# A change to a kernel

A Trainium2 kernel in raw Bass. Each change is traced through the code before it is run; then its result is given, and at the end why.

## The inputs

From the reference program:

~~~python
kernel_name = 'mk_seq_preln_d2_jaxref_r4_9aa738'
~~~

The reference program's inputs, by name, type and shape:

~~~text
L0_attn_x: float32 [4, 512, 512]
L0_attn_W_qkv: float32 [1536, 512]
L0_attn_W_o: float32 [512, 512]
L0_ffn_w1: float32 [1365, 512]
L0_ffn_w3: float32 [1365, 512]
L0_ffn_w2: float32 [512, 1365]
L1_attn_W_xproj: float32 [160, 512]
L1_attn_W_dt: float32 [512, 128]
L1_attn_b_dt: float32 [512]
L1_attn_A_log: float32 [512, 16]
L1_attn_D_param: float32 [512]
L1_ffn_ln1_w: float32 [512]
L1_ffn_ln2_w: float32 [512]
L1_ffn_kv_d_w: float32 [512, 128]
L1_ffn_q_d_w: float32 [512, 128]
L1_ffn_k_u_w: float32 [128, 256]
L1_ffn_v_u_w: float32 [128, 512]
L1_ffn_q_u_w: float32 [128, 256]
L1_ffn_rope_k_w: float32 [512, 256]
L1_ffn_rope_q_w: float32 [128, 256]
L1_ffn_o_w: float32 [512, 512]
L1_ffn_sh_gate: float32 [512, 256]
L1_ffn_sh_up: float32 [512, 256]
L1_ffn_sh_down: float32 [256, 512]
L1_ffn_r_gate: float32 [7, 512, 256]
L1_ffn_r_up: float32 [7, 512, 256]
L1_ffn_r_down: float32 [7, 256, 512]
L1_ffn_router_w: float32 [512, 7]
L1_ffn_router_b: float32 [7]
~~~

## The kernel

This version passes the check below. Parts that the changes do not touch are left out, as marked.

~~~python
from contextlib import ExitStack
import numpy as np
import concourse.bass as bass
from concourse import mybir
F32 = mybir.dt.float32
F32R = mybir.dt.float32r
BF16 = mybir.dt.bfloat16
U32 = mybir.dt.uint32
I32 = mybir.dt.int32
ALU = mybir.AluOpType
ACT = mybir.ActivationFunctionType
AX = mybir.AxisListType
P = 128
B, T, C = 4, 512, 512
NT = T // P
# ... lines 16 to 23 stand in the diff
RANK = 128
NR = 7
# ... lines 26 to 31 left out
TSIZE = 2 * NK * P + C
SCALE = HD ** -0.5
# ... lines 34 to 38 left out
for _name, _n in (("wo", NK * C), ("wx", NK * RANK), ("wbc", NK * 96), ("wdt", C), ("wkvd", NK * P),
                  ("wqd", NK * P), ("wq", C), ("wk", C // 2), ("wv", C), ("wkr", NK * C // 2),
                  ("wo1", NK * C), ("wr", NK * 8), ("ident", P), ("bdt", NK), ("dpar", NK),
                  ("alog", NK * NS), ("ln1", NK), ("ln2", NK), ("cos", NT * HD), ("sin", NT * HD),
                  ("cosd", NT * 2 * RD), ("sind", NT * 2 * RD), ("rb", 8), ("iota", 8),
                  ("ln2row", C), ("edges", OVER), ("first", 8), ("shift", 8), ("over", OVER)):
    PACK[_name] = (_at, _at + _n)
    _at += _n
# ... lines 47 to 88 stand in the diff
    KB = 1024
    base = 16512
    offs = {}
    def region(name, size):
        nonlocal base
        offs[name] = base
        base += size
    def at(name, shape, dtype, reg, off=0):
        return nc.alloc_sbuf_tensor_at(name, shape, dtype, offset=offs[reg] + off)
    region("pack", -(-NPACK * 4 // 32) * 32)
    region("packb", -(-NPACKB * 2 // 32) * 32)
# ... lines 100 to 106 stand in the diff
    assert base % 32 == 0
    pack = at("pack", [P, NPACK], F32, "pack")
    packb = at("packb", [P, NPACKB], BF16, "packb")
    ring = at("ring", [P, 3, ESIZE], F32, "ring")
    tern = at("tern", [P, 3, TSIZE], F32R, "tern")
    X = at("X", [P, NT, C], F32, "keep")
    ACC = at("ACC", [P, NT, C], F32, "keep", 8 * KB)
    XNX = [at(f"XNX{i}", [P, C], F32, *(("tern", (12 + 2 * i) * KB) if i < 3 else ("arena", 64 * KB))) for i in range(NT)]
# ... lines 115 to 121 stand in the diff
        so[0] += -(-int(np.prod(shape[1:])) * 4 // 32) * 32
        assert so[0] <= 5 * KB
        return t
    ST6 = small("ST6", [P, NT, 6])
    MV = small("MV", [P, NT, 2])
    RS = small("RS", [P, NT, 4])
    ST6X = small("ST6X", [P, NT, 6])
    MVX = small("MVX", [P, NT, 2])
    RSX = small("RSX", [P, NT, 2])
    HALF = small("HALF", [P, 32])
# ... lines 132 to 139 stand in the diff
    SPART = small("SPART", [P, 3, NM])
    SABS = small("SABS", [P, 3])
    THR = small("THR", [P, 8])
    PR = small("PR", [P, NT, 8])
# ... lines 144 to 149 left out
    OH = small("OH", [P, 2, NT, 8])
# ... lines 151 to 162 left out
    EBF = small("EBF", [P, OVER])
    EBI = small("EBI", [P, OVER], I32)
# ... lines 165 to 188 stand in the diff
    BG1 = at("BG1", [P, 2, T], F32, "arena", 20 * KB)
    BG = at("BG", [P, 2, T], F32, "arena", 24 * KB)
# ... lines 191 to 198 left out
    HC = at("HC", [P, 2, 2, T], F32, "tern")
# ... lines 200 to 229 left out
    wo1 = cst("wo1").rearrange("p (k n) -> p k n", k=NK)
# ... lines 231 to 238 left out
    ident = cst("ident")
# ... lines 240 to 244 left out
    identb, mask_q, lower, onesb = (packb[:, NS * P + n * P:NS * P + (n + 1) * P] for n in range(4))
    wqkv = ring[:, 0:2, :].rearrange("p s n -> p (s n)").rearrange("p (k n) -> p k n", k=NK)
    x_rows = x_in.rearrange("(b i p) c -> b p i c", b=B + 1, p=P)
    out_rows = out.rearrange("(b i p) c -> b p i c", b=B, p=P)
    A_PLACE = {0: (0, 0), 1: (1, 512), 3: (1, 896), 2: (2, 1024)}
    A_UNIT = [(0, 0, 512), (1, 512, 512), (2, 1024, 256)]
    with ExitStack() as ctx:
        ps = ctx.enter_context(nc.psum_tensor("ps", [P, 8, 512], F32))
        sems = []
        def sem(name):
            s = ctx.enter_context(nc.semaphore(name))
            sems.append(s.num)
            return s
# ... lines 258 to 268 left out
        stored = sem("stored")
# ... lines 270 to 284 left out
        n_base = sem("n_base")
# ... lines 286 to 288 left out
        y_base = sem("y_base")
        pool_step = sem("pool_step")
        t_full = sem("t_full")
        t_free = {"act": sem("t_free_act"), "dve": sem("t_free_dve")}
# ... lines 293 to 300 left out
        ss_ready = sem("ss_ready")
        rn_ready = sem("rn_ready")
# ... lines 303 to 310 stand in the diff
        a_sel = sem("a_sel")
# ... lines 312 to 314 left out
        recip_done = sem("recip_done")
        a_head = sem("a_head")
# ... lines 317 to 322 stand in the diff
        b_h1 = sem("b_h1")
# ... lines 324 to 347 left out
        c_ub = sem("c_ub")
# ... lines 349 to 355 stand in the diff
        c_xd = sem("c_xd")
# ... lines 357 to 369 left out
        e_comb = sem("e_comb")
# ... lines 371 to 382 left out
        m_ht = sem("m_ht")
# ... lines 384 to 395 stand in the diff
            if T_BEFORE[key]:
                t_emptied(pe, T_BEFORE[key])
            return T_BANK[key]
        def t_emptied(eng, key):
            eng.wait_ge(t_free[T_ENGINE[key]], T_COUNT[key])
        def pe_norm(pe, k, i):
            pe.wait_ge(n_xn, norm_count(k, i))
            bank = t_bank(pe, ("norm", k, i))
# ... lines 404 to 417 stand in the diff
                pe_project_tile(pe, wo, i)
            pe_norm(pe, 1, 0)
# ... lines 420 to 441 stand in the diff
                last = pe.matmul(ps[:, 2 + 3 * (i % 2) + part], XNT[:, k, tile(i)],
# ... lines 443 to 483 left out
        def pe_A_qk(pe, i):
            pe.wait_ge(qn_ready, i + 1)
            for z in range(2):
                bank = t_bank(pe, ("qk", i, z))
# ... lines 488 to 491 left out
        def heads_of(p):
            g, o = divmod(p, 2)
            return [(4 * g + r, slice(32 * r, 32 * r + 32)) for r in (o, o + 2)]
# ... lines 495 to 627 left out
        def pe_C_out(pe, experts):
            pe.wait_ge(c_y, 2 * NS - 3)
            pe.wait_ge(c_yt, 1)
            for i in range(NT):
                bank = t_bank(pe, ("y", i))
# ... lines 633 to 635 left out
            if experts:
                pe.wait_ge(c_hc, 2 * NS)
# ... lines 638 to 644 left out
        def pe_D(pe, experts):
# ... lines 646 to 654 left out
            for i in range(NT):
                if i >= 2:
                    pe.wait_ge(rope_parts, 3 * NT + 3 * (i - 1))
                    pe.wait_ge(p_copied, i - 1)
# ... lines 659 to 662 left out
                for k in range(NK):
                    last = pe.matmul(ps[:, b0 + 1, C // 2:C], XNT[:, k, tile(i)], wkr[:, k],
# ... lines 665 to 721 stand in the diff
                return (6 if m == 0 else 2) + n
# ... lines 723 to 754 left out
        def pe_counts(pe):
# ... lines 756 to 761 left out
            for j in range(NT):
                last = pe.matmul(ps[:, r_bank(), 64:72], onesb, MB[:, j], start=(j == 0), stop=(j == NT - 1),
                                 skip_group_check=True)
# ... lines 765 to 886 left out
        def v_stats(v, k, i, src):
            st, mv = (ST6X, MVX) if k == 0 else (ST6, MV)
            v.bn_stats(st[:, i], src).then_inc(n_stats, 1)
            v.wait_ge(n_stats, norm_count(k, i))
            v.bn_aggr(mv[:, i], st[:, i]).then_inc(n_aggr, 1)
        def v_normalize(v, k, i):
# ... lines 893 to 899 stand in the diff
                v.tensor_tensor(ACC[:, i], ACC[:, i], X[:, i], ALU.add).then_inc(y_base, 1)
                return
            if i >= 2:
                v.wait_ge(t_full, T_INDEX["norm", k, i - 2] + 1)
            elif k != 1:
                v.wait_ge(t_full, T_INDEX["norm", (k or NT) - 1, i + 2] + 1)
            if k == 0:
                v.tensor_scalar(XN[:, i % 2], XNX[i][:], MVX[:, i, 0:1], RSX[:, i, 1:2], ALU.subtract,
                                ALU.mult).then_inc(n_xn, 1)
                return
            r = RS[:, i, 3:4] if k == 3 else RS[:, i, 1:2]
            v.tensor_scalar(XN[:, i % 2], X[:, i], MV[:, i, 0:1], r, ALU.subtract, ALU.mult).then_inc(n_xn, 1)
        def v_evac_scaled(v, k, i, dst, w):
            v.wait_ge(t_full, T_INDEX["norm", k, i] + 1)
            v.tensor_tensor(dst[:, :, tile(i)],
# ... lines 915 to 941 stand in the diff
            v.transpose(TD[:], ps[:, odd]).then_inc(a_recip, 1)
            v.wait_ge(a_recip, 3 * p + 1)
            v.reciprocal(RDEN[:], TD[:].rearrange("p (k r) -> p k r", r=32)[:, :, 0]).then_inc(a_recip, 1)
# ... lines 945 to 947 left out
            v.transpose(RA[:].rearrange("p (k r) -> p k r", r=32),
                        RDEN[:].rearrange("p (k o) -> p k o", o=1).to_broadcast([P, 16, 32])).then_inc(a_recip, 1)
            v.wait_ge(a_recip, 3 * p + 3)
            for h, rows in heads_of(p):
                den = slice(rows.start + 32 - 64 * odd, rows.stop + 32 - 64 * odd)
                ins = v.tensor_tensor(AOT[rows, h // 4], ps[rows, odd], RA[den], ALU.mult)
            ins.then_inc(a_head, 1)
        def v_A(v, experts):
            for i in range(NT + 1):
                if i < NT:
# ... lines 958 to 968 left out
                    v.tensor_reduce(SS[:, i], SQ[:], AX.X, ALU.add).then_inc(ss_ready, 1)
# ... lines 970 to 1176 left out
        def v_combine(v, n):
            i, k = divmod(n, 2)
            v.wait_ge(moved[n], 32)
            if k:
                v.wait_ge(e_comb, n)
            v.scalar_tensor_tensor(ACC[:, i], gathered(n), WK[:, i, k:k + 1], ACC[:, i], ALU.mult,
                                   ALU.add).then_inc(e_comb, 1)
# ... lines 1184 to 1220 left out
        def v_C_end(v, experts):
# ... lines 1222 to 1224 left out
            for i in range(NT + 1):
                if i < NT:
                    v.wait_ge(t_full, T_INDEX["y", i] + 1)
                    v.tensor_tensor(X[:, i], X[:, i], ps[:, T_BANK["y", i]], ALU.add).then_inc(t_free["dve"], 1)
# ... lines 1229 to 1236 left out
        def v_D(v, experts):
            for i in range(NT):
                b0 = 2 + 3 * (i % 2)
                v.wait_ge(p_copied, i + 1)
                r = ps[:, b0:b0 + 2, C // 2:C].rearrange("p s (h d) -> p s h d", d=RD)
                if i:
                    v.wait_ge(qn_ready, NT + i)
                m1 = M1[:, :, 0:RD].rearrange("p (s h) d -> p s h d", s=2)
                m2 = M2[:, :, 0:RD].rearrange("p (s h) d -> p s h d", s=2)
                for s in range(2):
                    ins = v.tensor_tensor(m1[:, s], r[:, s], cos_d[:, i, s:s + 1, :].to_broadcast([P, NH, RD]),
                                          ALU.mult)
                ins.then_inc(rope_parts, 1)
                for z in range(2):
                    a, b = z * RD // 2, (1 - z) * RD // 2
                    for s in range(2):
                        ins = v.tensor_tensor(m2[:, s, :, a:a + RD // 2], r[:, s, :, b:b + RD // 2],
                                              sin_d[:, i, s:s + 1, a:a + RD // 2].to_broadcast([P, NH, RD // 2]),
                                              ALU.mult)
                    ins.then_inc(rope_parts, 1)
# ... lines 1257 to 1296 stand in the diff
                    v.wait_ge(y_base, i + 1)
                    v.tensor_tensor(ACC[:, i], ACC[:, i], ps[:, 2 + i], ALU.add).then_inc(x_added, 1)
                    v.wait_ge(x_added, 2 * NT + i + 1)
                    v_stats(v, 4, i, ACC[:, i])
                    v.wait_ge(n_aggr, norm_count(4, i))
                    v.scalar_tensor_tensor(RS[:, i, 0:1], MV[:, i, 0:1], MV[:, i, 0:1], MV[:, i, 1:2], ALU.mult,
# ... lines 1303 to 1308 stand in the diff
                step[0] += 1
                ins.then_inc(e_step, 1)
                v.wait_ge(e_step, step[0])
            v.wait_ge(e_logit, 1)
            lg = ps[:, r_bank(), 0:8 * NT].rearrange("p (i e) -> p i e", e=8)
            v.tensor_tensor(RT[:], lg, cst("rb").rearrange("p (o e) -> p o e", o=1).to_broadcast([P, NT, 8]),
# ... lines 1315 to 1317 left out
            for i in range(NT):
                ins = v.max(V8[:, i], PR[:, i])
            link(ins)
            for i in range(NT):
                ins = v.max_index(I8[:, i], V8[:, i], PR[:, i])
# ... lines 1323 to 1328 left out
            for k in range(2):
                ins = v.tensor_tensor(OH[:, k], iota, IF8[:, :, k:k + 1].to_broadcast([P, NT, 8]), ALU.is_equal)
# ... lines 1331 to 1334 left out
        def v_slots(v):
            step = [0]
# ... lines 1337 to 1351 left out
            v.tensor_tensor(CU[:], cum, row("first", [P, NT, 8], 1), ALU.add)
# ... lines 1353 to 1365 left out
        def s_copy_bank(s, key, dst):
            t_copy(s, s.copy, key, dst)
# ... lines 1368 to 1378 left out
        def s_A(s, experts):
# ... lines 1380 to 1395 left out
            for p in range(NP):
                for unit, (_, col, width) in enumerate(A_UNIT):
# ... lines 1398 to 1400 left out
                    s.activation(PT[:, p % 2, :, col:col + width], ps[:, 2 + 2 * unit:4 + 2 * unit, 0:width], ACT.Exp,
# ... lines 1402 to 1404 left out
        def s_rms(s, i):
            s.wait_ge(ss_ready, i + 1)
            s.activation(SS[:, i], SS[:, i], ACT.Sqrt, scale=1.0 / HD, bias=EPS[:]).then_inc(rn_ready, 1)
        def s_v(s, k, i):
# ... lines 1409 to 1415 stand in the diff
        def s_B(s, experts):
            for i in range(NT):
                key = ("norm", 1, i)
                s.wait_ge(t_full, T_INDEX[key] + 1)
                s.copy(XNH[:, :, tile(i)], ps[:, T_BANK[key]].rearrange("p (j t) -> p j t", j=NK)).then_inc(n_hi, 1)
            if not experts:
                s.wait_ge(thr_ready, 5)
            for m in range(NM):
# ... lines 1424 to 1430 left out
                s.copy(BGH[:, m % 2], BG[:, m % 2]).then_inc(b_hi, 1)
        def s_C_prep(s, experts):
# ... lines 1433 to 1435 left out
            for h in range(2):
                for i in (2 * h, 2 * h + 1):
                    s_copy_bank(s, ("norm", 2, i), XNT[:, :, tile(i)])
                half = slice(2 * P * h, 2 * P * (h + 1))
                s.wait_ge(c_dr, h + 1)
                s.copy(DR[:, half], ps[:, 5, half]).then_inc(c_drs, 1)
# ... lines 1442 to 1534 left out
        def s_C_end(s):
            for i in range(NT - 1):
                s.wait_ge(t_full, T_INDEX["norm", 3, i] + 1)
                for j in range(NK):
                    ins = s.activation(XNT[:, j, tile(i)], ps[:, T_BANK["norm", 3, i], tile(j)], ACT.Copy,
                                       scale=cst("ln1")[:, j:j + 1])
                ins.then_inc(t_free["act"], 1)
        def s_D(s, experts):
            s_C_end(s)
            s.wait_ge(lat_done, 1)
            s.copy(KVD[:], ps[:, 2]).then_inc(lat_copied, 1)
            s.wait_ge(lat_done, 2)
            s.copy(QD[:], ps[:, 3]).then_inc(lat_copied, 1)
            for i in range(NT):
                b0 = 2 + 3 * (i % 2)
                s.wait_ge(qk_done, NT + i + 1)
                qn = QN[:, i].rearrange("p (s h) d -> p s h d", s=2)
                for z, scale in enumerate((SCALE, 1.0)):
                    ins = s.activation(qn[:, z, :, 0:RD],
                                       ps[:, b0 + z, 0:C // 2].rearrange("p (h d) -> p h d", d=RD),
# ... lines 1555 to 1584 stand in the diff
                count[0] += 1
                ins.then_inc(pool_step, 1)
                p.wait_ge(pool_step, count[0])
            return link
        def p_rstd(p, link, k, i):
            p.wait_ge(n_aggr, norm_count(k, i))
            half = HALF[:, 0:1]
            if k == 0:
                link(p.tensor_scalar(RSX[:, i, 0:1], MVX[:, i, 1:2], LN_EPS, None, ALU.add))
                p.tensor_tensor(RSX[:, i, 1:2], RSX[:, i, 0:1], half, ALU.pow).then_inc(n_rstd, 1)
                return
            var = MV[:, i, 1:2]
            r = [RS[:, i, j:j + 1] for j in range(4)]
            if k > 1:
                p.wait_ge(n_xn, norm_count(k - 1, i))
                if k == 4:
                    p.wait_ge(y_base, i + 1)
            if k == 4:
                p.wait_ge(n_square, i + 1)
                link(p.tensor_scalar(r[2], r[0], RMS_EPS, None, ALU.add))
                p.tensor_tensor(r[1], r[2], half, ALU.pow).then_inc(n_rstd, 1)
                return
            if k < 3:
                link(p.tensor_scalar(r[0], var, LN_EPS, None, ALU.add))
                p.tensor_tensor(r[1], r[0], half, ALU.pow).then_inc(n_rstd, 1)
                return
            link(p.tensor_scalar(r[2], var, 1.0 + RMS_EPS, LN_EPS * RMS_EPS, ALU.mult, ALU.add))
            p.tensor_tensor(r[3], r[2], half, ALU.pow).then_inc(n_rstd, 1)
# ... lines 1613 to 1632 stand in the diff
            for blocks in (square[:, 7::12], square[:, 0:21:4]):
                ins = p.affine_select(blocks, blocks, [[0, blocks.shape[1]], [1, P]], ALU.is_ge, 0.0, base=0, channel_multiplier=-1)
            ins.then_inc(a_sel, 1)
        def p_scatter(p):
            p.wait_ge(r_idx, 1)
            for i in range(NT):
                for k in range(2):
                    p.indirect_dma_start(xg, bass.IndirectOffsetOnAxis(ap=IDX[:, k, i:i + 1], axis=0), XS[:, i],
                                         None).then_inc(moved[2 * i + k], 16)
        def p_gather(p, n):
            i, k = divmod(n, 2)
            if n == 0:
                for j in range(2):
                    p.wait_ge(y_stored[j], 16 * (NB // 2))
            p.indirect_dma_start(gathered(n), None, yg,
                                 bass.IndirectOffsetOnAxis(ap=IDX[:, k, i:i + 1], axis=0)).then_inc(moved[n], 16)
        def xs_all_sent(eng):
            for n in range(2 * NT):
                eng.wait_ge(moved[n], 16)
# ... lines 1652 to 1669 left out
        def p_C(p, experts):
            p_split(p, experts)
            for u in range(2, 2 * NS - 1):
# ... lines 1673 to 1686 left out
                if u in (20, 22):
                    q = u // 2 - 10
                    y = Y[:, 2 * q:2 * q + 2]
# ... lines 1690 to 1710 stand in the diff
            with nc.Block() as block:
                @block.sync
                def _(sp):
                    sp.dma_start(pack[:, NLATE:], pack_in[:, NLATE:]).then_inc(const_loaded, 16)
                    for i in range(NT):
                        sp.dma_start(XNX[i][:], x_rows[0][:, i]).then_inc(x_loaded, 16)
# ... lines 1717 to 1719 left out
                def _(p):
# ... lines 1721 to 1731 left out
                def _(s):
                    s.wait_ge(const_loaded, 16)
                    s.activation(AN[:], cst("alog"), ACT.Exp).then_inc(an_exp, 1)
                    for i in range(NT):
                        s.wait_ge(t_full, i + 1)
                        s.copy(XNT[:, :, tile(i)], ps[:, i].rearrange("p (j t) -> p j t", j=NK))
                @block.tensor
                def _(pe):
# ... lines 1740 to 1746 left out
                def _(v):
# ... lines 1748 to 1898 left out
        def finish():
            crowded[0] = False
            with nc.Block() as block:
                @block.sync
                def _(sp):
# ... lines 1904 to 1919 left out
                    for i in range(NT):
                        sp.wait_ge(e_comb, 2 * (i + 1))
                        sp.dma_start(out_rows[B - 1][:, i], ACC[:, i]).then_inc(stored, 16)
                    sp.wait_ge(stored, 16 * NT)
                @block.tensor
                def _(pe):
                    pe_experts(pe)
                @block.vector
                def _(v):
                    v_experts(v)
                @block.scalar
                def _(s):
                    s_experts(s)
                @block.gpsimd
                def _(p):
                    p_scatter(p)
                    for n in range(2 * NT):
                        p_gather(p, n)
# ... lines 1938 to 1946 stand in the diff
def kernel(**inputs):
# ... lines 1948 to 1999 left out
    tern = np.zeros((NM, P, TSIZE), np.float32)
# ... lines 2001 to 2007 left out
    experts = np.zeros((NE, P, ESIZE), np.float32)
# ... lines 2009 to 2012 left out
        experts[e] = np.concatenate([*gu, channel_blocks(d)], 1)
# ... lines 2014 to 2021 left out
    xg = nc.dram_tensor("xg", (NB * P, C), F32, kind="Internal").ap()
# ... lines 2023 to 2027 left out
~~~

## The check

Each version is built for the chip and then run in the instruction-level simulator with its race detector on. The run must end, and the outputs must be finite and agree with the reference within bounds. A version can fail by a data race, a semaphore race, a deadlock, NaN or inf, wrong values, a read of memory that it has not written, or a refusal by the build. The simulator fills memory that was never written with NaN and refuses most reads of bytes that still belong to an earlier tile.

## Change 1, to the kernel above

~~~diff
--- before.py
+++ after.py
@@ -16,8 +16,6 @@
 NK = C // P
 NH, HD = 16, 32
 RD = HD // 2
-GH = 2
-NG = NH // GH
 HID = int(2 * C * 4 / 3)
 NM = -(-HID // P)
 NS = 16
@@ -47,42 +45,44 @@
 NPACK = _at
 NLATE = PACK["ident"][0]
 NPACKB = NS * P + 4 * P
-NU = NH * NT
 NP = NH // 2
-def stack_of(h, j):
-    r = NT + 2 * h + j
-    return divmod(r, NT) if r < NG * NT else None
-NEXT_AT = {52 + 3 * i: i for i in range(NT)}
+D_TILES = ((3,), (2, 0), (1,))
+NU = len(D_TILES) * NP
+DEPTH = 3
+NEXT_AT = {14 + 2 * i: i for i in range(NT)}
 NORM_SLOT = {k: n for n, k in enumerate((1, 2, 3, 0, 4))}
 def norm_count(k, i):
     return NT * NORM_SLOT[k] + i + 1
 def d_transposes():
     for i in range(NT):
-        yield ("stack", 1, 0, i), ("dve", "act")[i % 2]
-    for u in range(NU + 2):
-        h, i = divmod(u, NT)
-        if u < NU and i % 2 == 0 and stack_of(h, i // 2):
-            g, t = stack_of(h, i // 2)
-            yield ("stack", 1, g, t), ("dve", "act")[t % 2]
-        if u >= 2:
-            yield ("p", u - 2), ("dve", "act")[(u - 2) % NT >= 2]
-        if u in NEXT_AT:
-            yield ("norm", 0, NEXT_AT[u]), "act"
+        for z in range(2):
+            yield ("qkd", i, z), ("act", "dve")[z]
+    for k in range(DEPTH, NU + DEPTH):
+        for x in range(2):
+            yield ("p", k - DEPTH, x), ("dve", "act")[x]
+        if k in NEXT_AT:
+            yield ("norm", 0, NEXT_AT[k]), "act"
+def d_parts(k):
+    p, m = divmod(k, len(D_TILES))
+    for i in D_TILES[m]:
+        n = (i + 1) * P
+        col = 3 * P if i == 0 else 0
+        yield i, n, [(x, 2 + 2 * m + x, col) if m < 2 else (x, 6, x * n) for x in range(2)]
+def d_column(i, x):
+    return 2 * (3, 2, 0, 1).index(i) + x
 T_USES = ([(("qk", i, z), ("act", "dve")[z]) for i in range(NT) for z in range(2)]
           + [(("norm", 1, i), "dve") for i in range(NT)]
           + [(("norm", 2, i), "act") for i in range(NT)]
           + [(("y", i), "dve") for i in range(NT)]
           + [(("norm", 3, i), ("act", "dve")[i == NT - 1]) for i in range(NT)]
           + list(d_transposes())
-          + [(("heads", 1, i), "act") for i in range(NT)]
           + [(("norm", 4, i), "act") for i in range(NT)])
 T_INDEX = {key: n for n, (key, _) in enumerate(T_USES)}
 T_ENGINE = dict(T_USES)
 T_COUNT = {key: sum(e == eng for _, e in T_USES[:n + 1]) for n, (key, eng) in enumerate(T_USES)}
 T_BANK, T_BEFORE, _held = {}, {}, {}
 for _n, (_key, _) in enumerate(T_USES):
-    _banks = (0, 1, 5) if _key[0] == "p" or _key[:2] in (("stack", 1), ("norm", 0)) else (0, 1)
-    T_BANK[_key] = _banks[_n % len(_banks)]
+    T_BANK[_key] = _key[2] if _key[0] == "p" else _n % 2
     T_BEFORE[_key] = _held.get(T_BANK[_key])
     _held[T_BANK[_key]] = _key
 def build(nc, x_in, pack_in, packb_in, wqkv_in, tern_in, exp_in, tern_q, xg, yg, out):
@@ -100,7 +100,7 @@
     region("ring", 3 * ESIZE * 4)
     region("tern", 3 * TSIZE * 4)
     region("keep", 3 * 8 * KB + 4 * KB)
-    region("v1", NT * NH * 33 * 4)
+    region("v1", 8 * KB)
     region("small", 5 * KB)
     region("ones", P * 4)
     region("arena", 0)
@@ -115,7 +115,6 @@
     XET = at("XET", [P, NK, T], F32, "keep", 16 * KB)
     XN = at("XN", [P, 2, C], F32, "keep", 24 * KB)
     VA = at("VA", [P, NT, NP, 3, HD], F32, "tern")
-    V1 = at("V1", [P, NT, NH, 33], F32, "v1")
     so = [0]
     def small(name, shape, dtype=F32):
         t = at(name, shape, dtype, "small", so[0])
@@ -132,8 +131,9 @@
     EPS = small("EPS", [P, 1])
     SS = small("SS", [P, NT, 32])
     RN = small("RN", [P, NT, 32])
-    DN = small("DN", [P, 2, NT])
-    NMX = small("NMX", [P, 4])
+    NMX = small("NMX", [P, 2, 8])
+    DEN = small("DEN", [P, 2, 8])
+    RDN = small("RDN", [P, 2, 8])
     AN = small("AN", [P, NK * NS])
     AB = small("AB", [P, NK * NS])
     NBD = small("NBD", [P, NK])
@@ -165,24 +165,22 @@
     ONES = at("ONES", [P, P], F32, "ones")
     XNT = at("XNT", [P, NK, T], F32, "arena", 16 * KB)
     QN = at("QN", [P, NT, 32, HD], F32, "arena")
-    QKS = at("QKS", [P, 2, 2 * GH, T], F32R, "arena", 24 * KB)
-    STK = at("STK", [P, 4, 2 * GH, 4, HD], F32R, "arena", 40 * KB)
     QT = at("QT", [P, NK, T], F32, "arena", 24 * KB)
     KT = at("KT", [P, NK, T], F32, "arena", 32 * KB)
     PT = at("PT", [P, 2, 2, 3 * T], F32, "arena", 40 * KB)
     RA = at("RA", [P, T], F32, "arena", 8 * KB)
     TD = at("TD", [P, T], F32, "arena", 0)
     RDEN = at("RDEN", [P, 16], F32, "arena", 2 * KB)
-    AOD = at("AOD", [P, NT, C], F32, "tern")
+    VD = at("VD", [P, NT, C], F32, "tern")
     AOT = at("AOT", [P, NK, T], F32, "arena", 16 * KB)
-    AOTD = at("AOTD", [P, NK, T], F32, "arena", 24 * KB)
+    AOTD = at("AOTD", [P, NK, T], F32, "arena", 8 * KB)
     M1 = at("M1", [P, 32, HD], F32, "arena", 48 * KB)
     M2 = at("M2", [P, 32, HD], F32, "arena", 52 * KB)
     SQ = at("SQ", [P, 32, HD], F32, "arena", 56 * KB)
     KVD = at("KVD", [P, T], F32, "tern", 8 * KB)
     QD = at("QD", [P, T], F32, "tern", 10 * KB)
-    PD = at("PD", [P, 3, T], F32, "arena", 48 * KB)
-    PTD = at("PTD", [P, 3, T], F32, "arena", 54 * KB)
+    PD = (at("PD0", [P, 4, T], F32, "v1"), at("PD1", [P, T], F32, "tern", 8 * KB))
+    PTD = at("PTD", [P, 2, 20, P], F32, "arena", 40 * KB)
     XNH = at("XNH", [P, NK, T], F32R, "arena")
     XNL = at("XNL", [P, NK, T], F32R, "arena", 8 * KB)
     BTH = at("BTH", [P, 2, T], F32, "arena", 16 * KB)
@@ -303,8 +301,6 @@
         rn_recip = sem("rn_recip")
         p_copied = sem("p_copied")
         qn_ready = sem("qn_ready")
-        stack_hi = sem("stack_hi")
-        stack_ready = sem("stack_ready")
         a_scores = sem("a_scores")
         a_exp = sem("a_exp")
         a_pv = sem("a_pv")
@@ -317,6 +313,7 @@
         d_scores = sem("d_scores")
         d_max = sem("d_max")
         d_exp = sem("d_exp")
+        d_scaled = sem("d_scaled")
         d_pv = sem("d_pv")
         d_head = sem("d_head")
         proj_done = sem("proj_done")
@@ -349,7 +346,6 @@
         c_b = sem("c_b")
         c_rowC = sem("c_rowC")
         c_da = sem("c_da")
-        ones_set = sem("ones_set")
         c_scan = sem("c_scan")
         c_hc = sem("c_hc")
         c_y = sem("c_y")
@@ -384,12 +380,6 @@
         m_d = sem("m_d")
         m_y = sem("m_y")
         assert max(sems) - min(sems) == len(sems) - 1
-        HIGH = (slice(0, 2), slice(0, 4, 2))
-        LOW = (slice(2, 4), slice(1, 4, 2))
-        def stack_parts(g, i, z):
-            st = STK[:, i].rearrange("p (s h) a d -> p s h a d", s=2)[:, z]
-            qn = QN[:, i].rearrange("p (s h) (o d) -> p s h o d", s=2, o=1)[:, z, GH * g:GH * (g + 1)]
-            return st, qn.to_broadcast([P, GH, 2, HD])
         def tile(i):
             return slice(i * P, (i + 1) * P)
         def t_bank(pe, key):
@@ -404,14 +394,6 @@
             for j in range(NK):
                 last = pe.transpose(ps[:, bank, tile(j)], (XS[:, i] if k == 4 else XN[:, i % 2])[:, tile(j)], ident)
             last.then_inc(t_full, 1)
-        def pe_stack(pe, g, i):
-            pe.wait_ge(stack_ready, 2 * (NT * g + i + 1))
-            bank = t_bank(pe, ("stack", 1, g, i))
-            for j in range(2 * GH):
-                last = pe.transpose(ps[:, bank, tile(j)],
-                                    STK[:, i, j].rearrange("p a d -> p (a d)").bitcast(F32),
-                                    ident)
-            last.then_inc(t_full, 1)
         def pe_project_A(pe):
             pe.wait_ge(a_head, NP)
             for i in range(NT - 1):
@@ -420,22 +402,16 @@
             pe_project_tile(pe, wo, NT - 1)
             pe_norm(pe, 1, 1)
         def pe_project_D(pe):
-            for i in range(NT):
-                pe.wait_ge(d_head, NH)
-                bank = t_bank(pe, ("heads", 1, i))
-                for j in range(NK):
-                    last = pe.transpose(ps[:, bank, tile(j)], AOD[:, i, tile(j)], ident)
-                last.then_inc(t_full, 1)
-                if i > 0:
-                    t_emptied(pe, ("heads", 1, i - 1))
-                    pe_project_tile(pe, wo1, i - 1, AOTD)
-            pe_norm(pe, 4, 0)
-            t_emptied(pe, ("heads", 1, NT - 1))
-            pe_project_tile(pe, wo1, NT - 1, AOTD)
+            pe.wait_ge(d_head, NK)
+            for i in range(NT):
+                if i == NT - 1:
+                    pe_norm(pe, 4, 0)
+                pe.matmul(ps[:, 2 + i], AOTD[:, NK - 1, tile(i)], wo1[:, NK - 1], start=False, stop=True,
+                          skip_group_check=True).then_inc(proj_done, 1)
             pe_norm(pe, 4, 1)
-        def pe_project_tile(pe, w, i, heads=AOT):
+        def pe_project_tile(pe, w, i):
             for k in range(NK):
-                last = pe.matmul(ps[:, 2 + i], heads[:, k, tile(i)], w[:, k], start=(k == 0), stop=(k == NK - 1))
+                last = pe.matmul(ps[:, 2 + i], AOT[:, k, tile(i)], w[:, k], start=(k == 0), stop=(k == NK - 1))
             last.then_inc(proj_done, 1)
         def pe_A_qkv(pe, i, part):
             for k in range(NK):
@@ -665,57 +641,96 @@
                                      start=(k == 0), stop=(k == NK - 1))
                 last.then_inc(qk_done, 1)
                 pe.matmul(ps[:, b0 + 2], KVD[:, tile(i)], wv, start=True, stop=True).then_inc(v_done, 1)
+                if i >= 2:
+                    pe_D_qk(pe, i - 2)
+            pe_D_qk(pe, NT - 2)
+            pe_D_qk(pe, NT - 1)
             pe.wait_ge(v_copied, 2 * NT)
-            pe.wait_ge(ones_set, 1)
             pe.wait_ge(rope_parts, 6 * NT)
             pe.wait_ge(p_copied, NT)
-            for i in range(NT):
-                pe_stack(pe, 0, i)
-            for u in range(NU + 4):
-                if u < NU:
-                    h, i = divmod(u, NT)
-                    g, hh = divmod(h, GH)
-                    if i == 0:
-                        t_emptied(pe, ("stack", 1, g, NT - 2))
-                        t_emptied(pe, ("stack", 1, g, NT - 1))
-                    if u >= 3:
-                        pe.wait_ge(d_exp, u - 2)
-                    bank = 2 + u % 3
-                    pe.matmul(ps[:, bank, 0:(i + 1) * P], QKS[:, g % 2, hh, tile(i)],
-                              QKS[:, g % 2, GH + hh, 0:(i + 1) * P], start=True, stop=False, skip_group_check=True)
-                    pe.matmul(ps[:, bank, tile(i)], identb, mask_q, start=False, stop=True,
-                              skip_group_check=True).then_inc(d_scores, 1)
-                    if i % 2 == 0 and stack_of(h, i // 2):
-                        pe_stack(pe, *stack_of(h, i // 2))
-                if 2 <= u < NU + 2:
-                    v = u - 2
-                    pe.wait_ge(d_exp, v + 1)
-                    bank = t_bank(pe, ("p", v))
-                    for kt in range(v % NT + 1):
-                        last = pe.transpose(ps[:, bank, tile(kt)], PD[:, v % 3, tile(kt)], ident)
-                    last.then_inc(t_full, 1)
-                if u >= 4:
-                    v = u - 4
-                    h, i = divmod(v, NT)
-                    t_emptied(pe, ("p", v))
-                    if i == 0 and h >= 2:
-                        pe.wait_ge(d_head, h - 1)
-                    for kt in range(i + 1):
-                        last = pe.matmul(ps[:, 6 + h % 2, 33 * i:33 * i + 33], PTD[:, v % 3, tile(kt)],
-                                         V1[:, kt, h], start=(kt == 0), stop=(kt == i))
-                    last.then_inc(d_pv, 1)
-                if u in NEXT_AT:
-                    pe_norm(pe, 0, NEXT_AT[u])
+            for z in range(2):
+                t_emptied(pe, ("qkd", NT - 1, z))
+            for k in range(NU + DEPTH + 1):
+                if k < NU:
+                    pe_D_scores(pe, k)
+                if k >= 9 and k % 6 == 3:
+                    pe_D_pv(pe, k // 6 - 1)
+                if DEPTH <= k < NU + DEPTH:
+                    pe_D_turn(pe, k - DEPTH)
+                if k in NEXT_AT:
+                    pe_norm(pe, 0, NEXT_AT[k])
+                if k in (NU, NU + 1):
+                    pe_D_project(pe, (0, 1) if k == NU else (2, 3))
             pe_project_D(pe)
             for i in range(2, NT):
                 pe_norm(pe, 4, i)
-        def copy_p(eng, copy, v):
-            key = ("p", v)
+        def pe_D_qk(pe, i):
+            pe.wait_ge(qn_ready, NT + i + 1)
+            pe.wait_ge(p_copied, i + 1)
+            for z in range(2):
+                bank = t_bank(pe, ("qkd", i, z))
+                for g in range(NK):
+                    h = NH * z + 4 * g
+                    last = pe.transpose(ps[:, bank, tile(g)], QN[:, i, h:h + 4].rearrange("p h d -> p (h d)"), ident)
+                last.then_inc(t_full, 1)
+        def pe_D_scores(pe, k):
+            p = k // len(D_TILES)
+            if k >= len(D_TILES):
+                pe.wait_ge(d_exp, k - len(D_TILES) + 1)
+            for i, n, places in d_parts(k):
+                for (h, rows), (_, bank, col) in zip(heads_of(p), places):
+                    pe.matmul(ps[:, bank, col:col + n], QT[rows, h // 4, tile(i)], KT[rows, h // 4, 0:n],
+                              start=True, stop=False, skip_group_check=True)
+            for i, n, places in d_parts(k):
+                for _, bank, col in places:
+                    last = pe.matmul(ps[:, bank, col + n - P:col + n], identb, mask_q, start=False, stop=True,
+                                     skip_group_check=True)
+            last.then_inc(d_scores, 1)
+        def pe_D_turn(pe, k):
+            pe.wait_ge(d_scaled, k + 1)
+            for x in range(2):
+                bank = t_bank(pe, ("p", k, x))
+                for i, n, places in d_parts(k):
+                    at = 3 * P if i == 0 else 0
+                    for kt in range(i + 1):
+                        place = at + (i - kt if x else kt) * P
+                        last = pe.transpose(ps[:, bank, place:place + P], probs(places[x])[:, tile(kt)], ident)
+                last.then_inc(t_full, 1)
+        def pe_D_pv(pe, g):
+            for x in range(2):
+                t_emptied(pe, ("p", 6 * g + 5, x))
+            if g:
+                pe.wait_ge(d_head, g)
+            for kt in range(NT):
+                n = (NT - kt) * P
+                for r in range(4):
+                    first = 16 - 4 * kt if r // 2 else 5 * kt
+                    last = pe.matmul(ps[32 * r:32 * r + 32, 7, kt * P:T], VD[:, kt, (4 * g + r) * HD:(4 * g + r + 1) * HD],
+                                     PTD[:, r % 2].rearrange("p s q -> p (s q)")[:, first * P:first * P + n],
+                                     start=(kt == 0), stop=(kt == NT - 1), skip_group_check=True)
+            last.then_inc(d_pv, 1)
+        def pe_D_project(pe, tiles):
+            pe.wait_ge(d_head, NK - 1)
+            pe.wait_ge(d_exp, NU - 2 if tiles[0] == 0 else NU - 1)
+            for i in tiles:
+                for k in range(NK - 1):
+                    pe.matmul(ps[:, 2 + i], AOTD[:, k, tile(i)], wo1[:, k], start=(k == 0), stop=False,
+                              skip_group_check=True)
+        def probs(place):
+            _, bank, col = place
+            return (PD[1] if bank == 6 else PD[0][:, bank - 2])[:, col:]
+        def copy_p(eng, copy, k, x):
+            key = ("p", k, x)
+            p = k // len(D_TILES)
             eng.wait_ge(t_full, T_INDEX[key] + 1)
-            if v >= 3:
-                eng.wait_ge(d_pv, v - 2)
-            n = (v % NT + 1) * P
-            copy(PTD[:, v % 3, 0:n], ps[:, T_BANK[key], 0:n]).then_inc(t_free[T_ENGINE[key]], 1)
+            if p >= 2:
+                eng.wait_ge(d_pv, p // 2)
+            for i, n, places in d_parts(k):
+                at = 3 * P if i == 0 else 0
+                first, step = (16 - 4 * i, 5) if x else (i, 4)
+                ins = copy(PTD[:, p % 2, first:first + step * i + 1:step],
+                           ps[:, T_BANK[key], at:at + n].rearrange("p (m q) -> p m q", q=P))
+            ins.then_inc(t_free[T_ENGINE[key]], 1)
         crowded = [True]
         def e_bank(m, n):
             if crowded[0]:
@@ -893,7 +908,7 @@
             v.wait_ge(n_rstd, norm_count(k, i))
             v.wait_ge(n_aggr, norm_count(k, i))
             if k == 4:
-                v.wait_ge(d_pv, NU)
+                v.wait_ge(d_pv, NK)
                 v.scalar_tensor_tensor(XS[:, i], ACC[:, i], RS[:, i, 1:2], cst("ln2row"), ALU.mult,
                                        ALU.mult).then_inc(n_xn, 1)
                 v.wait_ge(n_xn, norm_count(k, i))
@@ -915,27 +930,9 @@
                             ps[:, T_BANK["norm", k, i]].rearrange("p (j t) -> p j t", j=NK),
                             w.rearrange("p (j t) -> p j t", t=1).to_broadcast([P, NK, P]),
                             ALU.mult).then_inc(t_free["dve"], 1)
-        def evac_stack(eng, copy, s, g, i):
-            key = ("stack", s, g, i)
-            eng.wait_ge(t_full, T_INDEX[key] + 1)
-            if g >= 2:
-                eng.wait_ge(d_scores, NT * GH * (g - 1))
-            copy(QKS[:, g % 2, :, tile(i)],
-                 ps[:, T_BANK[key]].rearrange("p (j t) -> p j t", j=2 * GH)).then_inc(t_free[T_ENGINE[key]], 1)
         def t_copy(eng, copy, key, dst):
             eng.wait_ge(t_full, T_INDEX[key] + 1)
             copy(dst, ps[:, T_BANK[key]].rearrange("p (j t) -> p j t", j=NK)).then_inc(t_free[T_ENGINE[key]], 1)
-        def v_evac_stack(v, s, g, i):
-            if T_ENGINE["stack", s, g, i] == "dve":
-                evac_stack(v, v.tensor_copy, s, g, i)
-        def v_head(v, h):
-            v.wait_ge(d_pv, NT * (h + 1))
-            o = ps[:, 6 + h % 2, 0:33 * NT].rearrange("p (i d) -> p i d", d=33)
-            v.reciprocal(DN[:, h % 2], o[:, :, 32]).then_inc(recip_done, 1)
-            v.wait_ge(recip_done, h + 1)
-            v.tensor_tensor(AOD[:, :, h * HD:(h + 1) * HD], o[:, :, 0:HD],
-                            DN[:, h % 2].rearrange("p (i d) -> p i d", d=1).to_broadcast([P, NT, HD]),
-                            ALU.mult).then_inc(d_head, 1)
         def v_A_pair(v, p):
             v.wait_ge(a_pv, p + 1)
             odd = p % 2
@@ -1257,40 +1254,36 @@
                 v.wait_ge(rope_parts, 3 * NT + 3 * (i + 1))
                 v.tensor_tensor(QN[:, i, :, RD:HD], M1[:, :, 0:RD], M2[:, :, 0:RD],
                                 ALU.add).then_inc(qn_ready, 1)
-            for i in range(NT):
-                v_evac_stack(v, 1, 0, i)
-            for u in range(NU + 4):
-                h, i = divmod(u, NT)
-                if u < NU:
-                    v.wait_ge(d_scores, u + 1)
-                    if u >= 4:
-                        v.wait_ge(d_exp, u - 3)
-                    v.tensor_reduce(NMX[:, u % 4:u % 4 + 1], ps[:, 2 + u % 3, 0:(i + 1) * P], AX.X, ALU.max,
-                                    negate=True).then_inc(d_max, 1)
-                    if i % 2 == 0 and stack_of(h, i // 2):
-                        v_evac_stack(v, 1, *stack_of(h, i // 2))
-                if 2 <= u < NU + 2 and T_ENGINE["p", u - 2] == "dve":
-                    copy_p(v, v.tensor_copy, u - 2)
-                if h >= 2 and i == 0:
-                    v_head(v, h - 2)
-                if experts and u >= 30 and u % 4 == 2 and u < 30 + 8 * NT:
-                    v_combine(v, (u - 30) // 4)
-                if u + 3 in NEXT_AT:
-                    i = NEXT_AT[u + 3]
+                if i >= 2:
+                    t_copy(v, v.tensor_copy, ("qkd", i - 2, 1), KT[:, :, tile(i - 2)])
+            for i in range(2, NT):
+                t_copy(v, v.tensor_copy, ("qkd", i, 1), KT[:, :, tile(i)])
+            for k in range(NU + DEPTH):
+                if k < NU:
+                    v_D_max(v, k)
+                if 1 <= k <= NU:
+                    v_D_recip(v, k - 1)
+                if k >= DEPTH:
+                    copy_p(v, v.tensor_copy, k - DEPTH, 0)
+                if experts and 3 <= k < 3 + 2 * NT:
+                    v_combine(v, k - 3)
+                if k + 3 in NEXT_AT:
+                    i = NEXT_AT[k + 3]
                     if i == 0:
                         v.wait_ge(x_loaded, 16 * NT)
                     v_stats(v, 0, i, XNX[i][:])
-                if u + 1 in NEXT_AT:
-                    if experts and u + 1 == min(NEXT_AT):
-                        v.wait_ge(e_comb, 6)
-                    v_normalize(v, 0, NEXT_AT[u + 1])
-            v_head(v, NH - 1)
-            if experts:
-                v.wait_ge(stored, 16)
-            v.wait_ge(n_base, NT)
-            for i in range(NT):
-                v.tensor_scalar(ACC[:, i], X[:, i], MV[:, i, 0:1], RS[:, i, 1:2], ALU.subtract,
-                                ALU.mult).then_inc(y_base, 1)
+                if k + 1 in NEXT_AT:
+                    if experts:
+                        v.wait_ge(e_comb, 2 * NT)
+                    v_normalize(v, 0, NEXT_AT[k + 1])
+                if NU - NT <= k < NU:
+                    i = k - (NU - NT)
+                    if i == 0:
+                        v.wait_ge(n_base, NT)
+                        if experts:
+                            v.wait_ge(stored, 16)
+                    v.tensor_scalar(ACC[:, i], X[:, i], MV[:, i, 0:1], RS[:, i, 1:2], ALU.subtract,
+                                    ALU.mult).then_inc(y_base, 1)
             for i in range(NT + 1):
                 if i < NT:
                     v.wait_ge(proj_done, NT + i + 1)
@@ -1303,6 +1296,21 @@
                                            ALU.add).then_inc(n_square, 1)
                 if i:
                     v_normalize(v, 4, i - 1)
+        def v_D_max(v, k):
+            v.wait_ge(d_scores, k + 1)
+            p, m = divmod(k, len(D_TILES))
+            for i, n, places in d_parts(k):
+                _, bank, col = places[0]
+                src = (ps[:, 6].rearrange("p (x n) -> p x n", x=2) if m == 2 else ps[:, bank:bank + 2, col:col + n])
+                c = d_column(i, 0)
+                ins = v.tensor_reduce(NMX[:, p % 2, c:c + 2], src, AX.X, ALU.max, negate=True)
+            ins.then_inc(d_max, 1)
+        def v_D_recip(v, k):
+            v.wait_ge(d_exp, k + 1)
+            p, m = divmod(k, len(D_TILES))
+            c = d_column(D_TILES[m][0], 0)
+            n = 2 * len(D_TILES[m])
+            v.reciprocal(RDN[:, p % 2, c:c + n], DEN[:, p % 2, c:c + n]).then_inc(recip_done, 1)
         def v_route(v):
             step = [0]
             def link(ins):
@@ -1409,7 +1417,7 @@
             s.wait_ge(v_done, NT * k + i + 1)
             v = ps[:, 4 + 3 * (i % 2)]
             if k:
-                ins = s.copy(V1[:, i, :, 0:HD], v.rearrange("p (h d) -> p h d", d=HD))
+                ins = s.copy(VD[:, i], v)
             else:
                 ins = s.copy(VA[:, i, :, 0::2], v.rearrange("p (h o d) -> p h o d", o=2, d=HD))
             ins.then_inc(v_copied, 1)
@@ -1555,30 +1563,37 @@
                                        ACT.Copy, scale=scale)
                 ins.then_inc(p_copied, 1)
                 s_v(s, 1, i)
-            for i in range(NT):
-                if T_ENGINE["stack", 1, 0, i] == "act":
-                    evac_stack(s, s.copy, 1, 0, i)
-            for u in range(NU + 2):
-                h, i = divmod(u, NT)
-                if u < NU:
-                    s.wait_ge(d_max, u + 1)
-                    if u >= 3:
-                        s.wait_ge(t_full, T_INDEX["p", u - 3] + 1)
-                    s.activation(PD[:, u % 3, 0:(i + 1) * P], ps[:, 2 + u % 3, 0:(i + 1) * P], ACT.Exp,
-                                 bias=NMX[:, u % 4:u % 4 + 1]).then_inc(d_exp, 1)
-                    if i % 2 == 0 and stack_of(h, i // 2) and T_ENGINE[("stack", 1, *stack_of(h, i // 2))] == "act":
-                        evac_stack(s, s.copy, 1, *stack_of(h, i // 2))
-                if u - 1 in NEXT_AT:
-                    i = NEXT_AT[u - 1]
+                if i >= 2:
+                    s_copy_bank(s, ("qkd", i - 2, 0), QT[:, :, tile(i - 2)])
+            for i in range(2, NT):
+                s_copy_bank(s, ("qkd", i, 0), QT[:, :, tile(i)])
+            for k in range(NU + DEPTH + 2):
+                if k < NU:
+                    s_D_exp(s, k)
+                if DEPTH <= k < NU + DEPTH:
+                    copy_p(s, s.copy, k - DEPTH, 1)
+                if k in NEXT_AT:
+                    i = NEXT_AT[k]
                     s_copy_bank(s, ("norm", 0, i), XNT[:, :, tile(i)])
-                if u >= 2 and T_ENGINE["p", u - 2] == "act":
-                    copy_p(s, s.copy, u - 2)
-            for i in range(NT):
-                s_copy_bank(s, ("heads", 1, i), AOTD[:, :, tile(i)])
+                if k >= 10 and k % 6 == 4:
+                    g = k // 6 - 1
+                    s.wait_ge(d_pv, g + 1)
+                    s.copy(AOTD[:, g], ps[:, 7]).then_inc(d_head, 1)
             if experts:
                 s.wait_ge(e_comb, 2 * NT)
             for i in range(NT):
                 s_copy_bank(s, ("norm", 4, i), XET[:, :, tile(i)])
+        def s_D_exp(s, k):
+            s.wait_ge(d_max, k + 1)
+            p = k // len(D_TILES)
+            if k >= DEPTH:
+                s.wait_ge(t_full, T_INDEX["p", k - DEPTH, 1] + 1)
+            for i, n, places in d_parts(k):
+                for x, bank, col in places:
+                    c = d_column(i, x)
+                    ins = s.activation(probs(places[x])[:, 0:n], ps[:, bank, col:col + n], ACT.Exp,
+                                       bias=NMX[:, p % 2, c:c + 1], accum_out=DEN[:, p % 2, c:c + 1])
+            ins.then_inc(d_exp, 1)
         def pool_steps(p):
             count = [0]
             def link(ins):
@@ -1613,20 +1628,17 @@
         def p_base(p, link, i):
             link(p.tensor_scalar(RS[:, i, 0:1], MV[:, i, 1:2], LN_EPS, None, ALU.add))
             p.tensor_tensor(RS[:, i, 1:2], RS[:, i, 0:1], HALF[:, 0:1], ALU.pow).then_inc(n_base, 1)
-        def p_stack(p, g, i):
-            if g == 0:
-                p.wait_ge(qn_ready, NT + i + 1)
-                p.wait_ge(p_copied, i + 1)
-            else:
-                p.wait_ge(t_full, T_INDEX["stack", 1, g - 1, i] + 1)
-            for z in range(2):
-                st, qn = stack_parts(g, i, z)
-                p.tensor_copy(st[:, :, HIGH[z]], qn).then_inc(stack_hi, 1)
-            p.wait_ge(stack_hi, 2 * (NT * g + i + 1))
-            for z in range(2):
-                st, qn = stack_parts(g, i, z)
-                p.tensor_tensor(st[:, :, LOW[z]], qn, st[:, :, HIGH[z]].bitcast(F32),
-                                ALU.subtract).then_inc(stack_ready, 1)
+        def p_D_scale(p, k):
+            p.wait_ge(recip_done, k + 1)
+            pair, m = divmod(k, len(D_TILES))
+            for i, n, places in d_parts(k):
+                _, bank, col = places[0]
+                both = (PD[1][:].rearrange("p (x n) -> p x n", x=2) if m == 2
+                        else PD[0][:, bank - 2:bank, col:col + n])
+                c = d_column(i, 0)
+                ins = p.tensor_tensor(both, both, RDN[:, pair % 2, c:c + 2].rearrange("p (x o) -> p x o", o=1)
+                                      .to_broadcast([P, 2, n]), ALU.mult)
+            ins.then_inc(d_scaled, 1)
         def p_A_select(p, n):
             p.wait_ge(a_exp, 3 * (n + 1))
             square = PT[:, n % 2].rearrange("p x (k q) -> p (x k) q", q=P)
@@ -1690,21 +1702,21 @@
                     p.wait_ge(c_xd, 2 * q + 2)
                     p.wait_ge(c_y, u - 1 - q)
                     p.tensor_tensor(y, y, XNT[:, 2 * q:2 * q + 2], ALU.add).then_inc(c_xy, 1)
-            p.wait_ge(c_ub, NT * (NS + 1))
-            p.memset(V1[:, :, :, HD:HD + 1], 1.0).then_inc(ones_set, 1)
         def p_D(p, link, experts):
             for i in range(NT):
                 p_rstd(p, link, 3, i)
             for i in range(NT):
                 p_base(p, link, i)
-            for g in range(NG):
-                for i in range(NT):
-                    p_stack(p, g, i)
-                    if experts and 1 <= g <= NT and i % 2:
-                        p_gather(p, 2 * (g - 1) + i // 2)
-            for k in (0, 4):
-                for i in range(NT):
-                    p_rstd(p, link, k, i)
+            if experts:
+                p.wait_ge(t_full, T_INDEX["norm", 3, NT - 1] + 1)
+                for n in range(2 * NT):
+                    p_gather(p, n)
+            for k in range(NU):
+                p_D_scale(p, k)
+                if k + 4 in NEXT_AT:
+                    p_rstd(p, link, 0, NEXT_AT[k + 4])
+            for i in range(NT):
+                p_rstd(p, link, 4, i)
         def clear():
             nc.all_engine_barrier(sems_to_clear=range(min(sems), max(sems) + 1))
         def prologue():
@@ -1938,9 +1950,8 @@
                     p_settle(p)
         prologue()
         step(x_rows[1], None, False)
-        with nc.Fori(1, B) as b:
-            step(x_rows[bass.ds(b + 1, 1)].rearrange("o p i c -> (o p) i c"),
-                 out_rows[bass.ds(b - 1, 1)].rearrange("o p i c -> (o p) i c"), True)
+        for b in range(1, B):
+            step(x_rows[b + 1], out_rows[b - 1], True)
         finish()
 def channel_blocks(w):
     return w.reshape(-1, P, w.shape[1]).transpose(1, 0, 2).reshape(P, -1)
~~~

### Trace

1. The hunks in order.
- Constants: GH, NG and `stack_of` go. `D_TILES = ((3,), (2, 0), (1,))`, NU = 24, DEPTH = 3, and NEXT_AT = {14, 16, 18, 20}.
- `d_parts` and `d_column` are new, and `d_transposes` is changed. T_BANK becomes 0/1 only.
- Region "v1" becomes 8 KB; V1, QKS, STK and AOD go. NMX grows; DEN, RDN, VD, PD0, PD1 and a new PTD arrive. AOTD moves to arena 8 KB.
- Semaphores: `stack_hi`, `stack_ready` and `ones_set` go, `d_scaled` arrives.
- PE: `pe_D_qk`, `pe_D_scores`, `pe_D_turn`, `pe_D_pv`, `pe_D_project`. Banks 2..5 and 6 hold scores, 7 holds PV, 0/1 hold turns.
- DVE: `v_D_max`, `v_D_recip`. ACT: `s_D_exp` with `accum_out`, and AOTD copies. Pool: `p_D_scale`; the ones memset goes and gathers move.
- `Fori` becomes a Python `for`.

2. Memory. PD0 is 4*512*4 = 8 KB, exactly region "v1". PTD is 2*20*128*4 = 20 KB, arena 40..60 KB, below XNX[3] at 64 KB. It overlays M1, M2 and SQ. The first PTD copy needs turn 0, and PE turns only after `pe.wait_ge(rope_parts, 6 * NT)` and the `qkd` evacuations, so those scratch reads are over. PD1 overlays KVD at tern 8 KB. Its first write is exp 2, after `d_max` 3, hence after score matmuls issued behind every KVD read; the Trainium skill's TensorE page says matmuls finish in program order. The "small" growth is 128 bytes, but its total stands in left-out lines.

3. Does AOTD (8..16 KB) overwrite QN tiles 2 and 3 too early? The first `s.copy(AOTD[:, g], ps[:, 7])` waits `d_pv` 1, behind all QN transposes on PE. No clash.

4. Turn ring. k=3: `pe_D_turn(0)` waits `d_scaled` 1, uses banks 0 and 1, and DVE and ACT empty them. k=9: `pe_D_pv(0)` waits for copy 5 of both banks, turned at k=8, then turn 6 runs; copy 6 (p=2) waits `d_pv` 1, already issued. k=27: pv(3) waits for copy 23, turned at k=26. ACT reaches 28 in range(29) and gives `d_head` 4, which `pe_project_D` waits for. `pe_D_project` at k=24 wants `d_head` 3, given at ACT k=22. No cycle.

5. PTD slots. x=0, query i, key kt: slot i+4kt. x=1: 16-4i+5(i-kt) = 16+i-5kt. The first set is 0,1,2,3,5,6,7,10,11,15; the second is 16..19, 12..14, 8, 9, 4. They are disjoint. PV starts at 5kt or 16-4kt with 4-kt slots, which matches. Slices such as 4:20:5 give four entries. Indexing is right.

6. Reuse of PD, NMX, DEN and RDN. exp k waits `T_INDEX["p", k - DEPTH, 1] + 1`, so PD's previous occupant has been turned. NMX of pair p-2 was read by exp k-6, and scores k wait `d_exp` k-2. RDN is rewritten at k+6, after exp k+6 has waited for turn k+3, which waited for `d_scaled`. All are ordered by semaphores.

7. PSUM written-bits in the scores. Take k=1 (p=0, m=1). `d_parts` yields i=2, n=384, banks 4 and 5, column 0; then i=0, n=128, banks 4 and 5, column 384. The first loop issues, with `start=True, stop=False`:
- i=2, x=0 into bank 4 columns 0:384; x=1 into bank 5 columns 0:384.
- i=0, x=0 into bank 4 columns 384:512; x=1 into bank 5 columns 384:512.

Only then does the second loop issue the masks with `start=False` at `col + n - P:col + n`. What are the bits of bank 4 columns 256:384 at that point? The Trainium skill's PSUM page says a first matmul clears the bits of the whole 2 KiB bank on the quadrants it writes, whichever columns it covers. The output covers all 128 partitions, so the i=0 start clears all the bits of the i=2 group and sets only 384:512. The mask matmul for i=2 finds clear bits and overwrites: the diagonal block's q·k scores are replaced by the mask alone.

8. Is this closed anywhere? The data in columns 0:256 stays, since only bits are cleared. `skip_group_check=True` restores no bits. The removed code ran one score matmul, then its mask, in its own bank, so it never had two open groups. The A pass applies causality by `affine_select` on PT, so sharing a bank there needs no accumulation. Nothing closes it.

9. The same for m=2: i=1, n=256, bank 6. x=0 starts at columns 0:256, x=1 starts at 256:512 and clears bank 6. The mask for x=0 at 128:256 overwrites. So query tile 2 for every head, and query tile 1 for one head of each pair, get mask-only logits on the diagonal block. Unmasked diagonal logits become 0 where the mask is 0; everything stays finite and the softmax weights are wrong.

10. Bank 6 also takes matmuls from row tiles o and o+2 back to back: `QT[rows...]` with rows 32o and 32(o+2). The skill's PSUM page warns that different row tiles may not write one bank × quadrant at once, and nothing stands between the two. On the chip this is a collision. Whether the race detector models two writes on one engine's in-order queue is not shown by the code. In m=1 each of banks 4 and 5 gets a single row tile.

11. PV in bank 7: r=0..3 write different quadrants, so each `start=(kt == 0)` clears only its own quadrant. kt 1..3 accumulate into columns kt*P:512, set by kt=0. Correct. `pe_D_project` uses banks 2..5, one group each, closed by the last `start=False` matmul. Banks 2,3 are free at `d_exp` 22 and banks 4,5 at 23. Correct.

12. Loop and gathers. `x_rows[b + 1]` peaks at 4 of B+1 = 5, and `out_rows[b - 1]` at 2. Gathers wait for norm 3's last transpose; where `gathered(n)` lies is left out. Combines end at k=10, ahead of normalize 0 at k=13.

13. Weighing. The certain fault is the cleared bits in banks 4, 5 and 6, met at k=1 on every schedule and giving finite wrong attention. The bank 6 row-tile collision is second, and depends on what the detector follows. The remaining doubt is how far replaced diagonal logits move the output against the bound. The forecast is wrong values.

Verdict before the run: it gives wrong values (chance of passing: 27 in 100).

### Result

The version failed with a data race.

~~~text
PsumBankConflict: PSUM bank conflict (core 0): PE WRITE(ps) and the earlier PE WRITE(ps) both use PSUM bank 6, partitions 0-31, and nothing orders them: the earlier instruction is PE instruction #958 and engine PE is only synchronized with PE instructions through #945. PSUM collision: two Tensor Engine matmuls from different row tiles (stationary operands at SBUF partitions 0 and 64, tiling mode 32x128) write the same PSUM bank quadrant (partitions 0-127 and 0-127) without ordering. The PE array runs different row tiles of one tiling mode concurrently; on trn2 this is NRT error 1004 (PSUM_COLLISION) at 4 or more fp32 columns per matmul and silently wrong sums at 1-2 columns.
Prior Instruction I-1577 :  PE Matmult out=[dt.float32@ps_set+3072:[[4096, 128], [1, 256]]] in=[dt.float32@KT_107_set:[[2048, 32], [1, 256]], dt.float32@QT_106_set+128:[[2048, 32], [1, 128]]] start_tensor_calc=True stop_tensor_calc=False tile_size=(32, 128) tile_position=(0, 0) 
Current Instruction I-1578 :  PE Matmult out=[dt.float32@ps_set+3328:[[4096, 128], [1, 256]]] in=[dt.float32@KT_107_set+131072:[[2048, 32], [1, 256]], dt.float32@QT_106_set+131200:[[2048, 32], [1, 128]]] start_tensor_calc=True stop_tensor_calc=False tile_size=(32, 128) tile_position=(64, 0) 
~~~

## Trying a fix

Step 10 found this race: prior I-1577, PE instruction #958, is the score matmul of row tile (0, 0), and current I-1578 the one of (64, 0), both into bank 6, with PE synchronized only through #945. A repair that keeps both row tiles in bank 6 needs a completion wait or an explicit drain between them. Steps 7 and 9 also need each mask before the bank's next start.

~~~diff
--- before.py
+++ after.py
@@ -315,4 +315,5 @@
         d_exp = sem("d_exp")
         d_scaled = sem("d_scaled")
+        d_first = sem("d_first")
         d_pv = sem("d_pv")
         d_head = sem("d_head")
@@ -679,11 +680,13 @@
                 pe.wait_ge(d_exp, k - len(D_TILES) + 1)
             for i, n, places in d_parts(k):
-                for (h, rows), (_, bank, col) in zip(heads_of(p), places):
+                for (h, rows), (x, bank, col) in zip(heads_of(p), places):
+                    if bank == 6 and x == 1:
+                        pe.wait_ge(d_first, p + 1)
                     pe.matmul(ps[:, bank, col:col + n], QT[rows, h // 4, tile(i)], KT[rows, h // 4, 0:n],
                               start=True, stop=False, skip_group_check=True)
-            for i, n, places in d_parts(k):
-                for _, bank, col in places:
                     last = pe.matmul(ps[:, bank, col + n - P:col + n], identb, mask_q, start=False, stop=True,
                                      skip_group_check=True)
+                    if bank == 6 and x == 0:
+                        last.then_inc(d_first, 1)
             last.then_inc(d_scores, 1)
         def pe_D_turn(pe, k):
~~~

The wait for `d_first` at p + 1 puts the completed mask, and the score matmul in front of it, before the second row tile enters bank 6. Each mask now meets its own group's set bits, and a later start clears bits but no data. One increment per pair matches the count, and the semaphore lies inside the cleared range. The remaining risk is a hidden fault in left-out placements, chiefly of the gathers, or in the reused regions. Chance of passing: 77 in 100.

The patched version passed the check.

The pass agrees with the code, in which `d_first` orders the two row tiles in bank 6; the wait was not tested without the moved masks, and the patched version was not run on a chip. The patch cures the fault. Moving each mask behind its own scores was not tested alone, so the run does not prove that the cleared bits gave wrong values. Given up is the back-to-back issue of the two heads' score matmuls: in bank 6 a wait parts them, elsewhere a mask. All eight pairs of heads keep their banks.

## Why change 1 failed

The deciding rule is on the Trainium skill's PSUM page and in the message: TensorE writes from different row tiles of one tiling mode may not use one bank and quadrant at once, and software has to order them. Before the change the score matmuls took `QKS[:, g % 2, hh, tile(i)]`, all 128 partitions, so they were no separate row tiles.

A chip would be harmed: each matmul covers 256 columns, and both the page and the message give error 1004 from 4 columns up.

The trace in hindsight. Step 13 went wrong. Step 10 had found the pair but left open "Whether the race detector models two writes on one engine's in-order queue", and step 13 then ranked it second as a possible fault. The code issues the two matmuls adjacently on every trip with m = 2, so it is no less certain than the other. Wrong values are found by comparing outputs, while an unordered write that the detector knows is reported when it is met. The skill's warning that software must synchronize row tiles, with the stated race detector, pointed to that order.

The fault of steps 7 to 9 follows from the skill's zero-region rule, but no run shows it by itself. The patched version does not have it: each mask follows its own scores before the next `start=True` into that bank. The counts in steps 4, 5, 11 and 12 hold.

To carry over. When a change slices matmul operands at several 32-partition starts, list for each PSUM bank the row tiles that write it with no wait between. Two different row tiles of one tiling mode that write one bank and quadrant with no completion wait or explicit drain between them are a race even though one engine issues both.
